# A change to a kernel

A Trainium2 kernel in raw Bass. Each change is traced through the code before it is run; then its result is given, and at the end why.

## The inputs

From the reference program:

~~~python
kernel_name = 'mk_decoder_postln_d2_seqx_r8_528cd2'
~~~

The reference program's inputs, by name, type and shape:

~~~text
x: float32 [16, 64, 128]
ctx_1024: float32 [16, 64, 128]
L0_attn_qkv_w: float32 [128, 384]
L0_attn_qkv_b: float32 [384]
L0_attn_out_w: float32 [128, 128]
L0_attn_out_b: float32 [128]
L0_attn_g_attn: float32 [128]
L0_attn_b_attn: float32 [128]
L0_attn_g1: float32 [128]
L0_attn_b1: float32 [128]
L0_attn_g2: float32 [128]
L0_attn_b2: float32 [128]
L0_attn_w_ctx: float32 [128, 128]
L0_attn_w_x: float32 [128, 128]
L0_attn_b_inl: float32 [128]
L0_attn_ff_w1: float32 [128, 512]
L0_attn_ff_b1: float32 [512]
L0_attn_ff_w2: float32 [512, 128]
L0_attn_ff_b2: float32 [128]
L0_xattn_Wq: float32 [128, 128]
L0_xattn_Wkv: float32 [128, 16]
L0_xattn_Wo: float32 [128, 128]
L0_ffn_w1: float32 [512, 128]
L0_ffn_conv_w: float32 [512, 1, 3]
L0_ffn_conv_b: float32 [512]
L0_ffn_w2: float32 [128, 512]
L1_attn_w_qkv: float32 [16, 3, 128, 64]
L1_attn_w_o: float32 [1024, 128]
L1_xattn_w_q: float32 [128, 128]
L1_xattn_w_k: float32 [128, 128]
L1_xattn_w_v: float32 [128, 128]
L1_xattn_w_o: float32 [128, 128]
L1_ffn_wq: float32 [128, 128]
L1_ffn_wk: float32 [128, 128]
L1_ffn_wv: float32 [128, 128]
L1_ffn_wo: float32 [128, 128]
L1_ffn_w_router: float32 [128, 8]
L1_ffn_wg: float32 [8, 128, 384]
L1_ffn_wu: float32 [8, 128, 384]
L1_ffn_wd: float32 [8, 384, 128]
L1_ffn_g1: float32 [128]
L1_ffn_g2: float32 [128]
~~~

## The kernel

This version passes the check below. Parts that the changes do not touch are left out, as marked.

~~~python
from contextlib import ExitStack, contextmanager
import numpy as np
import concourse.bass as bass
from concourse import mybir
F32 = mybir.dt.float32
BF16 = mybir.dt.bfloat16
F32R = mybir.dt.float32r
U32 = mybir.dt.uint32
ALU = mybir.AluOpType
ACT = mybir.ActivationFunctionType
AX = mybir.AxisListType.X
P = 128
B, S, D = 16, 64, 128
NTOK = B * S
NT = NTOK // P
HALF = NTOK // 2
TH = NT // 2
H, HD = 16, 8
FF = 512
NC = FF // P
NP1, N1 = 8, 64
NE, HID = 8, 384
HC = HID // P
NPAR = 14 + 2 * NC
ROUND = 1.5 * 2.0**23
# ... lines 26 to 29 left out
        self.current, self.past, self.stage, self.parts, self.block = [], [], 0, 0, None
    def sb(self, name, shape, dt=F32):
        self.buf[name] = self.stack.enter_context(self.nc.sbuf_tensor(name, [P, *shape], dt))
        return self.buf[name]
    def __getitem__(self, name):
        return self.buf[name]
def stage_semaphores(nc, ch, *names):
    sems = [nc.alloc_semaphore(f"{n}_{ch.stage}_{ch.parts}") for n in names]
    ch.parts += 1
    ch.current += sems
    return sems
# ... lines 41 to 49 left out
    ch.past, ch.current = ch.current, []
# ... lines 51 to 54 left out
        ch.block = block
        yield
        ch.block = None
    ch.past, ch.current = ch.past + ch.current, []
    ch.stage += 1
def half_ready(eng, after, half):
    if after is not None:
        eng.wait_ge(after[0], after[1] * (half + 1))
def tile_cols(t, n=P):
    return bass.ds(t * n, n)
def load_inputs(nc, ch, ins, cst):
# ... lines 66 to 84 left out
    later = [
# ... lines 86 to 105 left out
    for e in range(2):
        for n, name in enumerate(("L1_ffn_wg", "L1_ffn_wu")):
            later.append((ch["We"][:, e, n * HID:(n + 1) * HID], ins[name][e]))
        later.append((ch["Wd"][:, e, :, :], ins["L1_ffn_wd"][e].rearrange("(c p) d -> p c d", p=P)))
    with ExitStack() as st:
        loaded, small_done, ones_set, turned, kept = stage_semaphores(
            nc, ch, "loaded", "small_done", "ones_set", "turned", "kept")
        psum = ch["psum"]
        block = st.enter_context(stage_block(nc, ch))
        all_loaded = 16 * len(first)
        @block.sync
        def _(sp):
            for dst, src in first[0::2]:
                sp.dma_start(dst, src).then_inc(loaded, 16)
# ... lines 120 to 131 stand in the diff
                act.dma_start(dst, src).then_inc(loaded, 16)
            act.wait_ge(turned, 1)
            act.activation(ch["params"][:, :], psum[:, 6, 0:NPAR], ACT.Copy).then_inc(kept, 1)
            act.wait_ge(kept, 1)
        @block.vector
        def _(dve):
            dve.memset(ch["ones"][:, :], 1.0).then_inc(ones_set, 1)
            dve.wait_ge(ones_set, 1)
        @block.tensor
        def _(pe):
            pe.wait_ge(loaded, all_loaded)
            pe.transpose(psum[:, 6, 0:NPAR], prow[0:NPAR, :], ch["identf"][0:NPAR, 0:NPAR]).then_inc(turned, 1)
    return later
def norm(nc, ch, src, dst, featT=None, gain=None, shift=None, eps=1e-5, rms=False, out=None, after=None):
    psum, par = ch["psum"], ch["params"]
    with ExitStack() as st:
        def sb(n, shape):
            return st.enter_context(nc.sbuf_tensor(f"{n}_{ch.stage}_{ch.parts}", [P, *shape], F32))
        stats, mv, rstd, var = sb("stats", [NT, 6]), sb("mv", [NT, 2]), sb("rstd", [NT]), sb("var", [NT])
        stats_done, agg_done, var_done, root_done, normed, turned, feat_kept, stored = stage_semaphores(
            nc, ch, "stats_done", "agg_done", "var_done", "root_done", "normed", "turned", "feat_kept", "stored")
        block = st.enter_context(stage_block(nc, ch))
        @block.vector
        def _(dve):
            for half in range(2):
                tiles = range(half * TH, (half + 1) * TH)
                cols = slice(half * TH, (half + 1) * TH)
                half_ready(dve, after, half)
                for t in tiles:
                    dve.bn_stats(stats[:, t, :], src[:, t, :]).then_inc(stats_done, 1)
# ... lines 162 to 165 left out
                if rms:
                    dve.tensor_tensor(var[:, cols], mv[:, cols, 0], mv[:, cols, 0], ALU.mult).then_inc(var_done, 1)
                    dve.wait_ge(var_done, 2 * half + 1)
                    dve.scalar_tensor_tensor(out=var[:, cols], in0=var[:, cols], scalar=eps, in1=mv[:, cols, 1],
                                             op0=ALU.add, op1=ALU.add).then_inc(var_done, 1)
                else:
                    dve.tensor_scalar(var[:, cols], mv[:, cols, 1], eps, None, ALU.add).then_inc(var_done, 2)
            for half in range(2):
                dve.wait_ge(root_done, half + 1)
                for t in range(half * TH, (half + 1) * TH):
# ... lines 176 to 178 left out
                    else:
                        dve.tensor_scalar(dst[:, t, :], src[:, t, :], mv[:, t, 0:1], rstd[:, t:t + 1], ALU.subtract,
                                          ALU.mult).then_inc(normed, 1)
            dve.wait_ge(normed, NT)
        @block.gpsimd
        def _(pool):
            for half in range(2):
                cols = slice(half * TH, (half + 1) * TH)
                pool.wait_ge(var_done, 2 * half + 2)
                pool.tensor_tensor(rstd[:, cols], var[:, cols], ch["minus_half"][:, cols], ALU.pow)\
                    .then_inc(root_done, 1)
        if featT is not None:
            @block.tensor
            def _(pe):
                for half in range(2):
                    for i in range(TH):
                        t = half * TH + i
                        pe.wait_ge(normed, t + 1)
                        mm = pe.transpose(psum[:, 6 + half, i * P:(i + 1) * P], dst[:, t, :], ch["identf"][:, :])
                    mm.then_inc(turned, 1)
            @block.scalar
            def _(act):
                for half in range(2):
                    act.wait_ge(turned, half + 1)
                    cols = featT[:, half * HALF:(half + 1) * HALF]
                    scale = par[:, gain:gain + 1] if gain is not None else 1.0
                    bias = par[:, shift:shift + 1] if shift is not None else 0.0
                    act.activation(cols, psum[:, 6 + half, :], ACT.Identity, scale=scale, bias=bias)\
                        .then_inc(feat_kept, 1)
                act.wait_ge(feat_kept, 2)
        if out is not None:
            @block.sync
            def _(sp):
                rows = out.rearrange("(t b) s d -> (b s) t d", b=2)
                for half in range(2):
                    sp.wait_ge(normed, TH * (half + 1))
                    sp.dma_start(rows[:, half * TH:(half + 1) * TH, :], dst[:, half * TH:(half + 1) * TH, :])\
                        .then_inc(stored, 16)
                sp.wait_ge(stored, 32)
    return (normed, TH), (feat_kept, 1)
def small_qkv(nc, ch, wq, wk, wv, srcq, srckv, bias=False, rotated=None, after=None):
    psum, par = ch["psum"], ch["params"]
# ... lines 221 to 223 left out
    with ExitStack() as st:
        qk_done, qk_kept, v_done, v_kept, rot_done, rot_kept, mixed, mixed_k = stage_semaphores(
            nc, ch, "qk_done", "qk_kept", "v_done", "v_kept", "rot_done", "rot_kept", "mixed", "mixed_k")
        block = st.enter_context(stage_block(nc, ch))
        order = (0, 1) if srcq is srckv else (1, 0)
        def four(pe, weights, done, free=None):
            for n, m in enumerate(order):
                src = srcq if m == 0 else srckv
# ... lines 232 to 241 left out
        def _(pe):
            four(pe, (wq, wk), qk_done)
            for half in range(2):
                for i in range(TH):
                    mm = pe.matmul(psum[:, 4 + half, i * P:(i + 1) * P], srckv[:, tile_cols(half * TH + i)], wv,
                                   start=True, stop=True)
                mm.then_inc(v_done, 1)
            if rotated is not None:
                four(pe, rotated, rot_done, qk_kept)
        @block.scalar
        def _(act):
            for at, n in enumerate((2 * order[0], 2 * order[0] + 1, 2 * order[1], 2 * order[1] + 1)):
                act.wait_ge(qk_done, at + 1)
                act.activation(QK[n // 2][:, n % 2, :], psum[:, n, :], ACT.Identity,
                               bias=par[:, 10 + n:11 + n] if bias else 0.0).then_inc(qk_kept, 1)
            if rotated is not None:
                for n in range(4):
                    act.wait_ge(rot_done, n + 1)
                    act.activation(ch["rot"][:, n, :], psum[:, n, :], ACT.Copy).then_inc(rot_kept, 1)
                act.wait_ge(rot_kept, 4)
            act.wait_ge(qk_kept, 4)
        @block.vector
        def _(dve):
# ... lines 265 to 269 left out
                    dve.tensor_tensor(v, p, ch["rows"][:, 0, :].unsqueeze(1).to_broadcast([P, TH, D]), ALU.add)\
# ... lines 271 to 273 left out
            if rotated is not None:
                for n in range(4):
# ... lines 276 to 282 left out
                    dve.tensor_tensor(x, x, r, ALU.add).then_inc(mixed, 1)
# ... lines 284 to 287 left out
            def _(pool):
                for n in range(4):
                    r = ch["rot"][:, n, :].rearrange("p (t s) -> p t s", s=S)
                    pool.wait_ge(rot_kept, n + 1)
                    pool.tensor_tensor(r, r, ch["sin"][:, :].unsqueeze(1).to_broadcast([P, NT, S]), ALU.mult)\
                        .then_inc(mixed_k, 1)
def small_attention(nc, ch, causal=False, zero_keys=0, loads=()):
    psum = ch["psum"]
    scale = float(HD) ** -0.5
    Qd, Kx, Vd, Pr, Pn, PT, mx, den, rden = (ch[n] for n in ("Qd", "Kx", "Vd", "Pr", "Pn", "PT", "mx", "den", "rden"))
    pad, AT = ch["pad"], ch["AT"]
    with ExitStack() as st:
        (keys_spread, query_placed, scores_done, max_done, pad_max, centred, exp_done, pad_done, sum_done, sum_pad,
         inverse_done, probs_done, turned, turned_kept, values_placed, pv_done, out_kept, arrived) = stage_semaphores(
# ... lines 302 to 304 left out
        block = st.enter_context(stage_block(nc, ch))
# ... lines 306 to 315 left out
        if loads:
            @block.sync
            def _(sp):
                for dst, src in loads:
                    sp.dma_start(dst, src).then_inc(arrived, 16)
                sp.wait_ge(arrived, 16 * len(loads))
        @block.gpsimd
        def _(pool):
            def spread_keys(t, s):
                pool.wait_ge(scores_done, t + 1)
                k = ch["KP"][:, :, tile_cols(t, S)]
                pool.tensor_tensor(Kx[:, s, :, :, :], k.unsqueeze(2).to_broadcast([P, 2, 8, S]),
                                   ch["head_of"][:, :].unsqueeze(1).unsqueeze(3).to_broadcast([P, 2, 8, S]),
                                   ALU.mult).then_inc(keys_spread, 1)
            def normalise(t, s):
                pool.wait_ge(inverse_done, t + 1)
                pool.wait_ge(turned, t + 1)
                pool.tensor_tensor(Pn[:, s, :, :], Pr[:, s, :, :],
                                   rden[:, s, :].unsqueeze(2).to_broadcast([P, H, S]), ALU.mult)\
                    .then_inc(probs_done, 1)
            def before():
                pool.sem_inc(probs_done, 2)
                spread_keys(0, 0)
# ... lines 339 to 347 stand in the diff
            def place_query(t, s):
                act.wait_ge(scores_done, t + 1)
                for b in range(2):
                    rows = slice(64 * b, 64 * b + 64)
                    act.activation(Qd[rows, s, :, 64 * b:64 * b + 64], ch["QP"][rows, :, tile_cols(t, S)], ACT.Copy)\
                        .then_inc(query_placed, 1)
            def place_values(t, s):
                act.wait_ge(pv_done, t + 1)
                for b in range(2):
                    for odd in range(2):
                        src = ch["V"][64 * b:64 * b + 64, bass.ds(t, 1), :].rearrange(
                            "p a (g m o d) -> p (a g) m o d", g=4, m=2, o=2)[:, :, :, odd, :]
                        dst = Vd[64 * odd:64 * odd + 64, s, b, :, :].rearrange("p g (a d) -> p g a d", d=HD)
                        act.activation(dst[:, :, odd:odd + 7:6, :], src, ACT.Copy).then_inc(values_placed, 1)
            def exponentials(t, s):
                act.wait_ge(centred, t + 3)
                act.activation(Pr[:, s, :, :], Pr[:, s, :, :], ACT.Exp, scale=scale).then_inc(exp_done, 1)
                if zero_keys:
                    act.activation(pad[:, s, :], mx[:, s, :], ACT.Exp, scale=-scale).then_inc(pad_done, 1)
            def keep_turned(t, s):
                act.wait_ge(turned, t + 3)
                act.wait_ge(pv_done, t + 1)
                for m in range(2):
                    act.activation(PT[:, s, 4 * m:4 * m + 4, :].rearrange("p h q -> p (h q)"), psum[:, 4 + m, :],
                                   ACT.Copy).then_inc(turned_kept, 1)
            def keep_out(t, s):
                act.wait_ge(pv_done, t + 3)
                act.activation(AT[:, tile_cols(t)], psum[:, 6 + s, 0:P], ACT.Copy).then_inc(out_kept, 1)
# ... lines 376 to 397 left out
        def _(dve):
            def scores_of(s):
                return psum[:, 2 * s:2 * s + 2, :].rearrange("p a (h k) -> p (a h) k", k=S)
            def find_max(t, s):
                dve.wait_ge(scores_done, t + 3)
                dve.tensor_reduce(mx[:, s, :], scores_of(s), AX, ALU.max).then_inc(max_done, 1)
# ... lines 404 to 477 left out
def project_add(nc, ch, wo, dst, adds, featT=None, feat_bias=None):
    psum, AT = ch["psum"], ch["AT"]
    with ExitStack() as st:
        proj_done, added, feat_done, feat_kept = stage_semaphores(nc, ch, "proj_done", "added", "feat_done",
                                                                  "feat_kept")
        block = st.enter_context(stage_block(nc, ch))
        @block.tensor
        def _(pe):
            for half in range(2):
                for i in range(TH):
                    mm = pe.matmul(psum[:, half, i * P:(i + 1) * P], AT[:, tile_cols(half * TH + i)], wo,
                                   start=True, stop=True)
                mm.then_inc(proj_done, 1)
            if featT is not None:
                for half in range(2):
                    pe.matmul(psum[:, 2 + half, :], wo, AT[:, half * HALF:(half + 1) * HALF], start=True, stop=True)\
                        .then_inc(feat_done, 1)
        @block.vector
        def _(dve):
            n = 0
            for half in range(2):
                dve.wait_ge(proj_done, half + 1)
                cols = slice(half * TH, (half + 1) * TH)
# ... lines 501 to 511 left out
            def _(act):
                for half in range(2):
                    act.wait_ge(feat_done, half + 1)
                    act.activation(featT[:, half * HALF:(half + 1) * HALF], psum[:, 2 + half, :], ACT.Identity,
                                   bias=ch["params"][:, feat_bias:feat_bias + 1]).then_inc(feat_kept, 1)
                act.wait_ge(feat_kept, 2)
    return added, len(adds)
def inner_steps(nc, ch, steps=8, dt=0.1):
    psum, xs, ctx = ch["psum"], ch["XT"], ch["LT"]
# ... lines 521 to 527 left out
        block = st.enter_context(stage_block(nc, ch))
# ... lines 529 to 531 left out
        def _(pe):
            with pe.Fori(0, steps) as i:
                for h in range(2):
                    pe.wait_ge(tanh_done[h], i + 1)
                    pe.matmul(psum[:, h, :], ch["wctx"][:, :], half_of(ctx, h), start=True, stop=False)
                    pe.wait_ge(state_done[h], i + 1)
                    pe.matmul(psum[:, h, :], ch["wx"][:, :], half_of(xs, h), start=False, stop=True)\
                        .then_inc(pre_done[h], 1)
# ... lines 540 to 588 left out
def turn_add(nc, ch, featT, dst, add):
    psum = ch["psum"]
    with ExitStack() as st:
        turned, added = stage_semaphores(nc, ch, "turned", "added")
        block = st.enter_context(stage_block(nc, ch))
        @block.tensor
        def _(pe):
            for half in range(2):
                for i in range(TH):
                    mm = pe.transpose(psum[:, half, i * P:(i + 1) * P], featT[:, tile_cols(half * TH + i)],
                                      ch["identf"][:, :])
                mm.then_inc(turned, 1)
        @block.vector
        def _(dve):
            for half in range(2):
                dve.wait_ge(turned, half + 1)
                cols = slice(half * TH, (half + 1) * TH)
                dve.tensor_tensor(dst[:, cols, :], psum[:, half, :].rearrange("p (t d) -> p t d", d=D),
                                  add[:, cols, :], ALU.add).then_inc(added, 1)
            dve.wait_ge(added, 2)
    return added, 1
def gelu_mlp(nc, ch, x0, x2, dst):
    psum, XT = ch["psum"], ch["XT"]
    with ExitStack() as st:
        hidden = st.enter_context(nc.sbuf_tensor("hidden", [P, NC, NTOK], F32))
        up_done, gelu_done, down_done, rest_done, added = stage_semaphores(
# ... lines 615 to 618 left out
        block = st.enter_context(stage_block(nc, ch))
        @block.tensor
        def _(pe):
# ... lines 622 to 650 left out
            for m in range(2):
                for c in range(NC):
                    at = m * FF // 2 + c * 64
# ... lines 654 to 659 left out
        def _(act):
            def gelu(half):
                for c in range(NC):
                    act.wait_ge(up_done, half * NC + c + 1)
                    act.activation(hidden[:, c, half * HALF:(half + 1) * HALF], psum[:, c, :], ACT.Gelu,
                                   bias=ch["params"][:, 14 + c:15 + c]).then_inc(gelu_done, 1)
# ... lines 666 to 672 left out
            act.activation(ch["yw"][:, :], psum[:, 6, :], ACT.Copy).then_inc(ready, 1)
# ... lines 674 to 678 left out
        def _(dve):
# ... lines 680 to 683 left out
            dve.tensor_tensor(dst[:, :, :], x0[:, :, :], x2[:, :, :], ALU.add).then_inc(rest_done, 1)
            dve.wait_ge(rest_done, 1)
            dve.tensor_tensor(dst[:, :, :], dst[:, :, :], ch["rows"][:, 2, :].unsqueeze(1).to_broadcast([P, NT, D]),
                              ALU.add).then_inc(rest_done, 1)
            dve.wait_ge(total_done, 1)
            dve.tensor_scalar(ch["wmean"][:, :], psum[:, 5, 0:2], 1.0 / (FF * D), 1e-5, ALU.mult, ALU.max)\
                .then_inc(scaled, 1)
            dve.wait_ge(scaled, 1)
            dve.reciprocal(ch["winv"][:, :], ch["wmean"][:, :]).then_inc(scaled, 1)
            dve.wait_ge(scaled, 2)
            for m, w in enumerate((w1, w2)):
                dve.tensor_scalar(w, w, ch["winv"][:, m:m + 1], ROUND, ALU.mult, ALU.add).then_inc(scaled, 1)
                dve.wait_ge(scaled, 3 + 2 * m)
                dve.tensor_scalar(w, w, -ROUND, 1.0, ALU.add, ALU.min).then_inc(scaled, 1)
# ... lines 698 to 700 left out
            for half in range(2):
                dve.wait_ge(down_done, half + 1)
                cols = slice(half * TH, (half + 1) * TH)
                dve.tensor_tensor(dst[:, cols, :], psum[:, 4 + half, :].rearrange("p (t d) -> p t d", d=D),
                                  dst[:, cols, :], ALU.add).then_inc(added, 1)
            dve.wait_ge(added, 2)
        @block.gpsimd
        def _(pool):
            for m in range(2):
                pool.tensor_copy(ch["xwkr"][:, m, :].rearrange("p (h d) -> p h d", d=HD),
                                 ch["xwkv"][:, m * HD:(m + 1) * HD].unsqueeze(1).to_broadcast([P, H, HD]))\
                    .then_inc(prepared, 1)
            for m, w in enumerate(("mwq", "mwk")):
                src = ch[w][:, :].rearrange("p (h r d) -> p h r d", r=2, d=HD // 2)
                turned = ch["mrot"][:, m, :].rearrange("p (h r d) -> p h r d", r=2, d=HD // 2)
                pool.tensor_scalar(turned[:, :, 0, :], src[:, :, 1, :], -1.0, None, ALU.mult).then_inc(prepared, 1)
                pool.tensor_copy(turned[:, :, 1, :], src[:, :, 0, :]).then_inc(prepared, 1)
            for e in range(2):
                pool.tensor_copy(ch["WH"][:, e, :], ch["We"][:, e, :]).then_inc(w_high, 1)
                pool.wait_ge(w_high, e + 1)
# ... lines 721 to 758 stand in the diff
            def own(ins):
                nonlocal n
# ... lines 761 to 882 stand in the diff
    with ExitStack() as st:
        def sb(n, shape):
            return st.enter_context(nc.sbuf_tensor(n, [P, *shape], F32))
        W, Wo = sb("W", [2, 3, 2, N1]), sb("Wo", [2, D])
        QK, Vp, ctx = sb("QK", [2, 2, NTOK]), sb("Vp", [2, 2, NT, N1]), sb("ctx", [2, NTOK])
        loaded = stage_semaphores(nc, ch, "loaded0", "loaded1")
        loaded_out = stage_semaphores(nc, ch, "loaded_out0", "loaded_out1")
        (qk_done, qk_kept, v_done, v_kept, scores_done, max_done, centred, exp_done, sum_done, inverse_done,
         probs_done, turned, turned_kept, pv_done, ctx_kept, out_done, added) = stage_semaphores(
            nc, ch, "qk_done", "qk_kept", "v_done", "v_kept", "scores_done", "max_done", "centred", "exp_done",
            "sum_done", "inverse_done", "probs_done", "turned", "turned_kept", "pv_done", "ctx_kept", "out_done",
            "added")
        (waited,) = stage_semaphores(nc, ch, "waited")
        block = st.enter_context(stage_block(nc, ch))
# ... lines 897 to 919 left out
        def _(pe):
            def project(j, i, s):
                pe.wait_ge(loaded[s], 32 * i + 32)
                pe.wait_ge(ctx_kept, 2 * j + 2)
                for m in range(2):
                    for half in range(2):
                        pe.wait_ge(qk_kept, 4 * j + 2 * m + half + 3)
                        pe.matmul(psum[:, half, :], W[:, s, m, :, :].rearrange("p a n -> p (a n)"),
                                  XT[:, half * HALF:(half + 1) * HALF], start=True, stop=True).then_inc(qk_done, 1)
# ... lines 929 to 935 left out
            def scores(j, s):
# ... lines 937 to 939 left out
                for t in range(NT):
                    for b in range(2):
                        for par in range(2):
                            rows, cols = slice(64 * par, 64 * par + 64), slice(t * P + 64 * b, t * P + 64 * b + 64)
# ... lines 944 to 953 left out
            def values(j, s, ahead):
# ... lines 955 to 958 left out
                for t in range(NT):
                    for b in range(2):
                        for par in range(2):
                            rows = slice(64 * par, 64 * par + 64)
# ... lines 963 to 1034 left out
        def _(pool):
            def step(j, i, s, one, two):
                pool.wait_ge(inverse_done, j + 1)
                pool.tensor_tensor(Pr[:, s, :, :], Pr[:, s, :, :], rden[:, s, :].unsqueeze(2).to_broadcast([P, 16, S]),
                                   ALU.mult).then_inc(probs_done, 1)
            pairs(pool, lambda: None, step)
# ... lines 1041 to 1081 left out
def experts(nc, ch, wg, wu, wd, dst):
    psum, XT, comb = ch["psum"], ch["XT"], ch["comb"]
    W, Wd, WH, WL = ch["We"], ch["Wd"], ch["WH"], ch["WL"]
    with ExitStack() as st:
        def sb(n, shape, dt=F32):
            return st.enter_context(nc.sbuf_tensor(f"{n}_{ch.stage}", [P, *shape], dt))
        XH, XL = sb("XH", [NTOK], F32R), sb("XL", [NTOK], F32R)
        rows = (XH, XL)
        sg, prod = sb("sg", [HC, HALF]), sb("prod", [2, HC, HALF])
        prob, top, at, atf = sb("prob", [NT, NE]), sb("top", [NT, 8]), sb("at", [NT, 8], U32), sb("atf", [NT, 8])
        hi, total, pick, iota = sb("hi", [NT]), sb("total", [NT]), sb("pick", [2, NT, NE]), ch["iota8"]
        loaded = stage_semaphores(nc, ch, "loaded0", "loaded1")
        logits_done, chain, exp_done = stage_semaphores(nc, ch, "logits_done", "chain", "exp_done")
        w_high, w_low, x_high, x_low = stage_semaphores(nc, ch, "w_high", "w_low", "x_high", "x_low")
        gate_done, up_done, silu_done, prod_done, down_done, added = stage_semaphores(
            nc, ch, "gate_done", "up_done", "silu_done", "prod_done", "down_done", "added")
        block = st.enter_context(stage_block(nc, ch))
# ... lines 1099 to 1107 left out
        def _(sp):
            def load(e, s):
                for n, w in enumerate((wg, wu)):
                    sp.dma_start(W[:, s, n * HID:(n + 1) * HID].unsqueeze(1),
                                 w[bass.ds(e, 1)].rearrange("e d n -> d e n")).then_inc(loaded[s], 16)
                sp.dma_start(Wd[:, s, :, :], wd[bass.ds(e, 1)].rearrange("e (c p) d -> p (e c) d", p=P))\
                    .then_inc(loaded[s], 16)
            with sp.Fori(1, NE // 2) as i:
                for s in range(2):
                    sp.wait_ge(down_done, 4 * i + 2 * s)
                    load(2 * i + s, s)
        @block.gpsimd
        def _(pool):
            def split(i, s):
                pool.wait_ge(loaded[s], 48 * i)
                pool.tensor_tensor(WH[:, s, :], W[:, s, :], ch["ones"][:, 0:1].to_broadcast([P, 2 * HID]), ALU.mult).then_inc(w_high, 1)
                pool.wait_ge(w_high, 2 * i + s + 1)
                pool.tensor_tensor(WL[:, s, :], W[:, s, :], WH[:, s, :].bitcast(F32), ALU.subtract).then_inc(w_low, 1)
            pool.sem_inc(w_high, 2)
            pool.sem_inc(w_low, 2)
            with pool.Fori(1, NE // 2) as i:
                split(i, 0)
                split(i, 1)
# ... lines 1131 to 1165 left out
        def _(act):
# ... lines 1167 to 1171 left out
            for half in range(2):
                cols = slice(half * HALF, (half + 1) * HALF)
# ... lines 1174 to 1180 left out
        def _(dve):
# ... lines 1182 to 1188 left out
            def add(u, i, k):
# ... lines 1190 to 1192 left out
                for i4 in range(TH):
                    t = half * TH + i4
                    dve.scalar_tensor_tensor(out=dst[:, t, :], in0=psum[:, 6 + half, i4 * P:(i4 + 1) * P],
                                             scalar=comb[:, t, bass.ds(2 * i + k // 2, 1)], in1=dst[:, t, :],
                                             op0=ALU.mult, op1=ALU.add).then_inc(added, 1)
# ... lines 1198 to 1202 left out
            for half in range(2):
                cols = slice(half * HALF, (half + 1) * HALF)
                dve.wait_ge(x_high, half + 1)
                dve.tensor_tensor(XL[:, cols], XT[:, cols], XH[:, cols].bitcast(F32), ALU.subtract).then_inc(x_low, 1)
            n = 0
            def own(*ins):
                nonlocal n
                for x in ins:
                    x.then_inc(chain, 1)
                n += len(ins)
                dve.wait_ge(chain, n)
# ... lines 1214 to 1234 left out
            dve.sem_inc(added, 8)
            multiply(0, 0)
            units(dve, step)
def decoder(nc, ins, cst, out):
    with ExitStack() as stack:
        ch = Chip(nc, stack)
        ch.buf["psum"] = stack.enter_context(nc.psum_tensor("psum", [P, 8, 512], F32))
        for name in ("X", "A", "R"):
            ch.sb(name, [NT, D])
        for name in ("XT", "CT", "AT", "LT"):
            ch.sb(name, [NTOK])
        for name in ("QP", "KP"):
            ch.sb(name, [2, HALF])
        ch.sb("V", [NT, D])
        ch.sb("rot", [4, HALF])
        ch.sb("Kx", [2, 2, 8, S])
        ch.sb("Qd", [2, 2, P])
        ch.sb("Vd", [2, 2, 4, 64])
        ch.sb("Pr", [2, H, S])
        ch.sb("Pn", [2, H, S])
        ch.sb("PT", [2, 8, P])
# ... lines 1256 to 1261 stand in the diff
        ch.sb("causal", [S], BF16)
        ch.sb("causalf", [S])
        ch.sb("head_of", [8])
        ch.sb("iota8", [NE])
        ch.sb("cos", [S])
        ch.sb("sin", [S])
        ch.sb("wqkv0", [3 * D])
        for name in ("wo0", "wctx", "wx", "xwq", "xwo", "mwq", "mwk", "mwv", "mwo"):
            ch.sb(name, [D])
        ch.sb("xwkv", [2 * HD])
        ch.sb("C", [NT, D])
        ch.sb("We", [2, 2 * HID])
        ch.sb("Wd", [2, HC, D])
        ch.sb("WH", [2, 2 * HID], F32R)
# ... lines 1276 to 1283 left out
        ch.sb("convw", [NC, 3])
        ch.sb("absum", [2])
        ch.sb("wmean", [2])
# ... lines 1287 to 1292 left out
        ch.sb("rows", [3, D])
        ch.sb("prow", [P])
        ch.sb("params", [NPAR])
        X, R, A, XT, CT, LT = (ch[n] for n in ("X", "R", "A", "XT", "CT", "LT"))
        later_loads = load_inputs(nc, ch, ins, cst)
        w = ch["wqkv0"]
        with joined_stages(nc, ch):
            _, feat = norm(nc, ch, X, R, XT, gain=0, shift=1)
            small_qkv(nc, ch, w[:, 0:D], w[:, D:2 * D], w[:, 2 * D:3 * D], XT, XT, bias=True, after=feat)
        small_attention(nc, ch, causal=True, loads=later_loads)
        with joined_stages(nc, ch):
            rows = project_add(nc, ch, ch["wo0"][:, :], A, [X, ch["rows"][:, 1, :]], featT=LT, feat_bias=7)
            norm(nc, ch, A, R, XT, gain=2, shift=3, after=rows)
        inner_steps(nc, ch)
        with joined_stages(nc, ch):
            rows = turn_add(nc, ch, XT, A, A)
            norm(nc, ch, A, R, XT, gain=4, shift=5, after=rows)
        gelu_mlp(nc, ch, X, A, R)
        with joined_stages(nc, ch):
            _, feat = norm(nc, ch, R, X, XT)
            small_qkv(nc, ch, ch["xwq"][:, :], ch["xwkr"][:, 0, :], ch["xwkr"][:, 1, :], XT, CT, after=feat)
# ... lines 1314 to 1322 stand in the diff
            _, feat = norm(nc, ch, X, X, XT)
            small_qkv(nc, ch, yw[:, 0:D], yw[:, D:2 * D], yw[:, 2 * D:3 * D], XT, CT, after=feat)
        small_attention(nc, ch)
        with joined_stages(nc, ch):
            rows = project_add(nc, ch, yw[:, 3 * D:4 * D], R, [X])
            rows, _ = norm(nc, ch, R, X, after=rows)
            _, feat = norm(nc, ch, X, R, XT, gain=8, eps=1e-6, rms=True, after=rows)
            small_qkv(nc, ch, ch["mwq"][:, :], ch["mwk"][:, :], ch["mwv"][:, :], XT, XT,
                      rotated=(ch["mrot"][:, 0, :], ch["mrot"][:, 1, :]), after=feat)
        small_attention(nc, ch, causal=True)
        with joined_stages(nc, ch):
            rows = project_add(nc, ch, ch["mwo"][:, :], R, [X])
            norm(nc, ch, R, A, XT, gain=9, eps=1e-6, rms=True, after=rows)
        experts(nc, ch, ins["L1_ffn_wg"], ins["L1_ffn_wu"], ins["L1_ffn_wd"], R)
        with joined_stages(nc, ch):
            rows = sum_rows(nc, ch, R, X)
            norm(nc, ch, R, X, out=out, after=rows)
        nc.clear_and_free_semaphores(ch.past)
def sum_rows(nc, ch, dst, add):
    with ExitStack() as st:
        (added,) = stage_semaphores(nc, ch, "added")
        block = st.enter_context(stage_block(nc, ch))
        @block.vector
        def _(dve):
            for half in range(2):
                cols = slice(half * TH, (half + 1) * TH)
                dve.tensor_tensor(dst[:, cols, :], dst[:, cols, :], add[:, cols, :], ALU.add).then_inc(added, 1)
            dve.wait_ge(added, 2)
# ... lines 1351 to 1381 left out
~~~

## The check

Each version is built for the chip and then run in the instruction-level simulator with its race detector on. The run must end, and the outputs must be finite and agree with the reference within bounds. A version can fail by a data race, a semaphore race, a deadlock, NaN or inf, wrong values, a read of memory that it has not written, or a refusal by the build. The simulator fills memory that was never written with NaN and refuses most reads of bytes that still belong to an earlier tile. The race detector takes semaphore waits and drains, with what follows from them, as order. Queue order serves between TensorE's matmuls and transposes, except in the row-tile case below; on another engine it does not order a compute instruction's write after an earlier compute instruction's read, whatever the distance. It also counts as data races, when nothing orders them, two engines on one PSUM bank and 32-partition quadrant, reads included; two matmuls from different row tiles of one tiling mode into one bank and quadrant; and two Pool instructions in which different Q7 cores both read or both write the same 16 partitions, the cores being counted from each operand's start partition. A wait on an engine's compute instruction covers its earlier compute instructions. Most reads of SBUF or PSUM bytes last written under another tensor's name are refused, padding included.

## Change 1, to the kernel above

~~~diff
--- before.py
+++ after.py
@@ -120,12 +120,13 @@
         @block.gpsimd
         def _(pool):
             pool.memset(ch["minus_half"][:, :], -0.5).then_inc(small_done, 1)
+            pool.memset(ch["unround"][:, :], -ROUND).then_inc(small_done, 1)
             pool.memset(ch["Qd"][:, :, :, :], 0.0).then_inc(small_done, 1)
             pool.memset(ch["Vd"][:, :, :, :, :], 0.0).then_inc(small_done, 1)
             pool.wait_ge(loaded, all_loaded)
             pool.tensor_copy(ch["identb"][:, :], ch["identf"][:, :]).then_inc(small_done, 1)
             pool.tensor_copy(ch["causal"][:, :], ch["causalf"][:, :]).then_inc(small_done, 1)
-            pool.wait_ge(small_done, 5)
+            pool.wait_ge(small_done, 6)
         @block.scalar
         def _(act):
             for dst, src in first[1::2]:
@@ -339,9 +340,9 @@
                 spread_keys(1, 1)
                 spread_keys(2, 0)
             def step(t, s):
-                normalise(t, s)
                 if has(t, 3):
                     spread_keys(t + 3, 1 - s)
+                normalise(t, s)
             rounds(pool, before, step)
         @block.scalar
         def _(act):
@@ -721,38 +722,32 @@
                 pool.tensor_tensor(ch["WL"][:, e, :], ch["We"][:, e, :], ch["WH"][:, e, :].bitcast(F32), ALU.subtract)\
                     .then_inc(prepared, 1)
             pool.wait_ge(prepared, 8)
-def quantize(dve, chain, at, dst, src, tmp, scale, clipped=True):
-    dve.tensor_scalar(tmp, src, scale, ROUND, ALU.mult, ALU.add).then_inc(chain, 1)
-    dve.wait_ge(chain, at + 1)
-    dve.tensor_scalar(tmp, tmp, ROUND + 127.0, ROUND - 128.0, ALU.min, ALU.max).then_inc(chain, 1)
-    dve.wait_ge(chain, at + 2)
-    return dve.tensor_scalar(dst, tmp, -ROUND, None, ALU.add)
-def quantized_ffn(nc, ch, x, dst):
+def quantized_ffn(nc, ch, x, dst, after=None):
     psum, identf, identb = ch["psum"], ch["identf"], ch["identb"]
     wT = ch["wternT"]
     w1T, w2T = wT[:, 0, :], wT[:, 1, :].rearrange("p (c d) -> p c d", d=D)
     with ExitStack() as st:
         def sb(n, shape, dt=F32):
-            return st.enter_context(nc.sbuf_tensor(n, [P, *shape], dt))
+            return st.enter_context(nc.sbuf_tensor(f"{n}_{ch.stage}", [P, *shape], dt))
         xq, xqT = sb("xq", [NT, D], BF16), sb("xqT", [NTOK], BF16)
-        tmp, row_scale = sb("tmp", [NTOK]), sb("row_scale", [NTOK])
+        tmp, row_scale = sb("tmp", [NT, D]), sb("row_scale", [NTOK])
         amax, inv, back = sb("amax", [2, NT]), sb("inv", [2, NT]), sb("back", [2, NT])
-        grid, mix = sb("grid", [2, NTOK]), sb("mix", [NC, NTOK])
-        hq, hqT = sb("hq", [2, FF], BF16), sb("hqT", [2, FF], BF16)
-        htmp = sb("htmp", [2, FF])
-        (chain, x_quantized, x_turned, x_kept, rows_done, rows_kept, hid_done, grid_done, centre_done, conv_done,
-         silu_done, h_turned, h_quantized, hq_turned, hq_kept, down_done, added) = stage_semaphores(
-            nc, ch, "chain", "x_quantized", "x_turned", "x_kept", "rows_done", "rows_kept", "hid_done", "grid_done",
-            "centre_done", "conv_done", "silu_done", "h_turned", "h_quantized", "hq_turned", "hq_kept", "down_done",
-            "added")
+        grid, mix = sb("grid", [2, HALF]), sb("mix", [NC, NTOK])
+        htmp, hq, hqT = sb("htmp", [TH, FF]), sb("hq", [TH, FF], BF16), sb("hqT", [2, FF], BF16)
+        (chain, x_clipped, x_quantized, x_turned, x_kept, rows_done, rows_kept, hid_done, grid_done, centre_done,
+         left_done, conv_done, silu_done, h_turned, h_rounded, h_clipped, h_quantized, hq_turned, hq_kept, down_done,
+         added) = stage_semaphores(
+            nc, ch, "chain", "x_clipped", "x_quantized", "x_turned", "x_kept", "rows_done", "rows_kept", "hid_done",
+            "grid_done", "centre_done", "left_done", "conv_done", "silu_done", "h_turned", "h_rounded", "h_clipped",
+            "h_quantized", "hq_turned", "hq_kept", "down_done", "added")
         block = st.enter_context(stage_block(nc, ch))
         UNITS = 2 * NC
-        def seqs(a, c, half):
-            return a[:, c, half * HALF:(half + 1) * HALF].rearrange("p (b s) -> p b s", s=S)
-        def add_tile(dve, t):
-            dve.wait_ge(down_done, t + 1)
-            dve.scalar_tensor_tensor(out=dst[:, t, :], in0=psum[:, 6 + t % 2, 0:D], scalar=back[:, 1, t:t + 1],
-                                     in1=x[:, t, :], op0=ALU.mult, op1=ALU.add).then_inc(added, 1)
+        def hidden_bank(t):
+            return (2, 3, 4, 5, 0, 1, 4, 5)[t]
+        def seqs(half, c):
+            return mix[:, c, half * HALF:(half + 1) * HALF].rearrange("p (b s) -> p b s", s=S)
+        def taps(u):
+            return grid[:, u % 2, :].rearrange("p (b s) -> p b s", s=S)
         @block.vector
         def _(dve):
             n = 0
@@ -761,122 +756,169 @@
                 ins.then_inc(chain, 1)
                 n += 1
                 dve.wait_ge(chain, n)
+            def scales(m, cols):
+                own(dve.tensor_scalar(amax[:, m, cols], amax[:, m, cols], 1e-5, None, ALU.max))
+                own(dve.reciprocal(inv[:, m, cols], amax[:, m, cols]))
+                own(dve.tensor_scalar(inv[:, m, cols], inv[:, m, cols], 127.0, None, ALU.mult))
+                own(dve.tensor_scalar(back[:, m, cols], amax[:, m, cols], ch["wmean"][:, m:m + 1], 1.0 / 127.0, ALU.mult,
+                                      ALU.mult))
+            half_ready(dve, after, 1)
             own(dve.tensor_reduce(amax[:, 0, :], x[:, :, :], AX, ALU.max, apply_absolute_value=True))
-            own(dve.tensor_scalar(amax[:, 0, :], amax[:, 0, :], 1e-5, None, ALU.max))
-            own(dve.reciprocal(inv[:, 0, :], amax[:, 0, :]))
-            own(dve.tensor_scalar(inv[:, 0, :], inv[:, 0, :], 127.0, None, ALU.mult))
-            own(dve.tensor_scalar(back[:, 0, :], amax[:, 0, :], ch["wmean"][:, 0:1], 1.0 / 127.0, ALU.mult, ALU.mult))
-            for t in range(NT):
-                own(dve.tensor_scalar(tmp[:, tile_cols(t)], x[:, t, :], inv[:, 0, t:t + 1], ROUND, ALU.mult, ALU.add))
-            own(dve.tensor_scalar(tmp[:, :], tmp[:, :], ROUND + 127.0, ROUND - 128.0, ALU.min, ALU.max))
-            dve.tensor_scalar(xq[:, :, :].rearrange("p t d -> p (t d)"), tmp[:, :], -ROUND, None, ALU.add)\
-                .then_inc(x_quantized, 1)
+            scales(0, slice(0, NT))
+            for half in range(2):
+                for t in range(half * TH, (half + 1) * TH):
+                    dve.tensor_scalar(tmp[:, t, :], x[:, t, :], inv[:, 0, t:t + 1], ROUND, ALU.mult, ALU.add)\
+                        .then_inc(chain, 1)
+                n += TH
+                dve.wait_ge(chain, n)
+                cols = slice(half * TH, (half + 1) * TH)
+                dve.tensor_scalar(tmp[:, cols, :], tmp[:, cols, :], ROUND + 127.0, ROUND - 128.0, ALU.min, ALU.max)\
+                    .then_inc(x_clipped, 1)
             for u in range(UNITS):
-                c, half = divmod(u, 2)
-                dve.wait_ge(rows_kept, 2)
+                half, c = divmod(u, NC)
+                dve.wait_ge(rows_kept, half + 1)
                 dve.wait_ge(hid_done, u + 1)
                 if u >= 2:
                     dve.wait_ge(centre_done, u - 1)
-                cols = slice(half * HALF, (half + 1) * HALF)
-                dve.tensor_tensor(grid[:, u % 2, 0:HALF], psum[:, u % 2, :], row_scale[:, cols], ALU.mult)\
-                    .then_inc(grid_done, 1)
+                    dve.wait_ge(conv_done, u - 1)
+                dve.tensor_tensor(grid[:, u % 2, :], psum[:, u % 2, :], row_scale[:, half * HALF:(half + 1) * HALF],
+                                  ALU.mult).then_inc(grid_done, 1)
                 dve.wait_ge(grid_done, u + 1)
                 dve.wait_ge(centre_done, u + 1)
-                g = grid[:, u % 2, 0:HALF].rearrange("p (b s) -> p b s", s=S)
-                y = seqs(mix, c, half)
-                dve.scalar_tensor_tensor(out=y[:, :, 1:S], in0=g[:, :, 0:S - 1], scalar=ch["convw"][:, c, 0:1],
-                                         in1=y[:, :, 1:S], op0=ALU.mult, op1=ALU.add).then_inc(conv_done, 1)
-                dve.wait_ge(conv_done, 2 * u + 1)
-                dve.scalar_tensor_tensor(out=y[:, :, 0:S - 1], in0=g[:, :, 1:S], scalar=ch["convw"][:, c, 2:3],
-                                         in1=y[:, :, 0:S - 1], op0=ALU.mult, op1=ALU.add).then_inc(conv_done, 1)
+                y = seqs(half, c)
+                dve.scalar_tensor_tensor(out=y[:, :, 1:S], in0=taps(u)[:, :, 0:S - 1], scalar=ch["convw"][:, c, 0:1],
+                                         in1=y[:, :, 1:S], op0=ALU.mult, op1=ALU.add).then_inc(left_done, 1)
+            for half in range(2):
+                tiles, cols = range(half * TH, (half + 1) * TH), slice(half * TH, (half + 1) * TH)
+                for t in tiles:
+                    dve.wait_ge(h_turned, t + 1)
+                    dve.tensor_reduce(amax[:, 1, t:t + 1], psum[:, hidden_bank(t), :], AX, ALU.max,
+                                      apply_absolute_value=True).then_inc(chain, 1)
+                n += TH
+                dve.wait_ge(chain, n)
+                scales(1, cols)
+                for t in tiles:
+                    if half:
+                        dve.wait_ge(h_quantized, t - TH + 1)
+                    dve.tensor_scalar(htmp[:, t % TH, :], psum[:, hidden_bank(t), :], inv[:, 1, t:t + 1], ROUND,
+                                      ALU.mult, ALU.add).then_inc(h_rounded, 1)
             for t in range(NT):
-                s = t % 2
-                dve.wait_ge(h_turned, t + 1)
-                own(dve.tensor_reduce(amax[:, 1, t:t + 1], psum[:, 2 + s, :], AX, ALU.max, apply_absolute_value=True))
-                own(dve.tensor_scalar(amax[:, 1, t:t + 1], amax[:, 1, t:t + 1], 1e-5, None, ALU.max))
-                own(dve.reciprocal(inv[:, 1, t:t + 1], amax[:, 1, t:t + 1]))
-                own(dve.tensor_scalar(inv[:, 1, t:t + 1], inv[:, 1, t:t + 1], 127.0, None, ALU.mult))
-                own(dve.tensor_scalar(back[:, 1, t:t + 1], amax[:, 1, t:t + 1], ch["wmean"][:, 1:2], 1.0 / 127.0,
-                                      ALU.mult, ALU.mult))
-                quantize(dve, chain, n, hq[:, s, :], psum[:, 2 + s, :], htmp[:, s, :], inv[:, 1, t:t + 1])\
-                    .then_inc(h_quantized, 1)
-                n += 2
-                if t:
-                    add_tile(dve, t - 1)
-            add_tile(dve, NT - 1)
+                dve.wait_ge(down_done, t + 1)
+                dve.scalar_tensor_tensor(out=dst[:, t, :], in0=psum[:, 2 + t // TH, tile_cols(t % TH)],
+                                         scalar=back[:, 1, t:t + 1], in1=x[:, t, :], op0=ALU.mult, op1=ALU.add)\
+                    .then_inc(added, 1)
             dve.wait_ge(added, NT)
+        @block.gpsimd
+        def _(pool):
+            for u in range(UNITS):
+                half, c = divmod(u, NC)
+                pool.wait_ge(left_done, u + 1)
+                y = seqs(half, c)
+                pool.scalar_tensor_tensor(out=y[:, :, 0:S - 1], in0=taps(u)[:, :, 1:S], scalar=ch["convw"][:, c, 2:3],
+                                          in1=y[:, :, 0:S - 1], op0=ALU.mult, op1=ALU.add).then_inc(conv_done, 1)
+            for t in range(NT):
+                pool.wait_ge(h_rounded, t + 1)
+                pool.tensor_scalar(htmp[:, t % TH, :], htmp[:, t % TH, :], ROUND + 127.0, ROUND - 128.0, ALU.min,
+                                   ALU.max).then_inc(h_clipped, 1)
         @block.scalar
         def _(act):
-            act.wait_ge(x_turned, 1)
-            act.activation(xqT[:, :], psum[:, 4, :].bitcast(BF16), ACT.Copy).then_inc(x_kept, 1)
-            for half in range(2):
+            for half in range(2):
+                cols = slice(half * TH, (half + 1) * TH)
+                act.wait_ge(x_clipped, half + 1)
+                act.activation(xq[:, cols, :], tmp[:, cols, :], ACT.Identity, bias=ch["unround"][:, :])\
+                    .then_inc(x_quantized, 1)
+            for half in range(2):
+                cols = slice(half * HALF, (half + 1) * HALF)
                 act.wait_ge(rows_done, half + 1)
-                act.activation(row_scale[:, half * HALF:(half + 1) * HALF], psum[:, 6 + half, :], ACT.Copy)\
-                    .then_inc(rows_kept, 1)
+                act.activation(row_scale[:, cols], psum[:, 6 + half, :], ACT.Copy).then_inc(rows_kept, 1)
+                act.wait_ge(x_turned, half + 1)
+                act.activation(xqT[:, cols], psum[:, 4 + half, 0:HALF // 2].bitcast(BF16), ACT.Copy).then_inc(x_kept, 1)
             def silu(u):
-                c, half = divmod(u, 2)
-                act.wait_ge(conv_done, 2 * u + 2)
-                a = mix[:, c, half * HALF:(half + 1) * HALF]
-                act.activation(a, a, ACT.Silu).then_inc(silu_done, 1)
+                half, c = divmod(u, NC)
+                act.wait_ge(conv_done, u + 1)
+                act.activation(seqs(half, c), seqs(half, c), ACT.Silu).then_inc(silu_done, 1)
             for u in range(UNITS):
-                c, half = divmod(u, 2)
+                half, c = divmod(u, NC)
                 act.wait_ge(grid_done, u + 1)
-                act.activation(mix[:, c, half * HALF:(half + 1) * HALF], grid[:, u % 2, 0:HALF], ACT.Identity,
-                               scale=ch["convw"][:, c, 1:2], bias=ch["params"][:, 14 + NC + c:15 + NC + c]).then_inc(centre_done, 1)
-                if u:
-                    silu(u - 1)
+                act.activation(seqs(half, c), taps(u), ACT.Identity, scale=ch["convw"][:, c, 1:2],
+                               bias=ch["params"][:, 14 + NC + c:15 + NC + c]).then_inc(centre_done, 1)
+                if u >= 2:
+                    silu(u - 2)
+            silu(UNITS - 2)
             silu(UNITS - 1)
-            for t in range(NT):
+            def keep(t):
                 act.wait_ge(hq_turned, t + 1)
                 if t >= 2:
                     act.wait_ge(down_done, t - 1)
-                act.activation(hqT[:, t % 2, :], psum[:, 4 + t % 2, 0:FF // 2].bitcast(BF16), ACT.Copy)\
+                act.activation(hqT[:, t % 2, :], psum[:, 6 + t % 2, 0:FF // 2].bitcast(BF16), ACT.Copy)\
                     .then_inc(hq_kept, 1)
+            for t in range(NT):
+                act.wait_ge(h_clipped, t + 1)
+                if t >= TH:
+                    act.wait_ge(hq_turned, t - TH + 1)
+                act.activation(hq[:, t % TH, :], htmp[:, t % TH, :], ACT.Identity, bias=ch["unround"][:, :])\
+                    .then_inc(h_quantized, 1)
+                if t:
+                    keep(t - 1)
+            keep(NT - 1)
         @block.tensor
         def _(pe):
-            pe.wait_ge(x_quantized, 1)
-            for t in range(NT):
-                mm = pe.transpose(psum[:, 4, t * 64:(t + 1) * 64].bitcast(BF16), xq[:, t, :], identb[:, :])
-            mm.then_inc(x_turned, 1)
+            pe.wait_ge(chain, 5)
             for half in range(2):
                 for i in range(TH):
                     t = half * TH + i
                     mm = pe.matmul(psum[:, 6 + half, i * P:(i + 1) * P], back[:, 0, t:t + 1].to_broadcast([P, P]),
                                    identf[:, :], start=True, stop=True)
                 mm.then_inc(rows_done, 1)
-            pe.wait_ge(x_kept, 1)
+            for half in range(2):
+                pe.wait_ge(x_quantized, half + 1)
+                for i in range(TH):
+                    mm = pe.transpose(psum[:, 4 + half, i * 64:(i + 1) * 64].bitcast(BF16), xq[:, half * TH + i, :],
+                                      identb[:, :])
+                mm.then_inc(x_turned, 1)
+            def turn_hidden(t):
+                pe.wait_ge(silu_done, NC if t < TH else UNITS)
+                if t < TH:
+                    pe.wait_ge(x_kept, 2)
+                else:
+                    pe.wait_ge(grid_done, UNITS)
+                    pe.wait_ge(h_rounded, TH)
+                for c in range(NC):
+                    mm = pe.transpose(psum[:, hidden_bank(t), c * P:(c + 1) * P], mix[:, c, tile_cols(t)], identf[:, :])
+                mm.then_inc(h_turned, 1)
             for u in range(UNITS):
-                c, half = divmod(u, 2)
+                half, c = divmod(u, NC)
+                pe.wait_ge(x_kept, half + 1)
                 if u >= 2:
                     pe.wait_ge(grid_done, u - 1)
                 pe.matmul(psum[:, u % 2, :], w1T[:, c * P:(c + 1) * P], xqT[:, half * HALF:(half + 1) * HALF],
                           start=True, stop=True).then_inc(hid_done, 1)
-            def turn_hidden(t):
-                pe.wait_ge(silu_done, UNITS - 1 if t < TH else UNITS)
-                if t >= 2:
-                    pe.wait_ge(h_quantized, t - 1)
-                for c in range(NC):
-                    mm = pe.transpose(psum[:, 2 + t % 2, c * P:(c + 1) * P], mix[:, c, tile_cols(t)], identf[:, :])
-                mm.then_inc(h_turned, 1)
-            turn_hidden(0)
-            for t in range(NT):
-                if t + 1 < NT:
-                    turn_hidden(t + 1)
+            for t in range(TH):
+                turn_hidden(t)
+            def turn_rows(t):
                 pe.wait_ge(h_quantized, t + 1)
-                pe.wait_ge(rows_kept, 2)
                 if t >= 2:
                     pe.wait_ge(hq_kept, t - 1)
                 for c in range(NC):
-                    mm = pe.transpose(psum[:, 4 + t % 2, c * 64:(c + 1) * 64].bitcast(BF16),
-                                      hq[:, t % 2, c * P:(c + 1) * P], identb[:, :])
+                    mm = pe.transpose(psum[:, 6 + t % 2, c * 64:(c + 1) * 64].bitcast(BF16),
+                                      hq[:, t % TH, c * P:(c + 1) * P], identb[:, :])
                 mm.then_inc(hq_turned, 1)
+            for t in range(NT):
+                if t == 1:
+                    for later in range(TH, NT):
+                        turn_hidden(later)
+                if t == 0:
+                    pe.wait_ge(rows_kept, 2)
+                    turn_rows(t)
+                if t + 1 < NT:
+                    turn_rows(t + 1)
                 pe.wait_ge(hq_kept, t + 1)
-                if t >= 2:
-                    pe.wait_ge(added, t - 1)
+                pe.wait_ge(h_rounded, TH)
                 for c in range(NC):
-                    mm = pe.matmul(psum[:, 6 + t % 2, 0:D], hqT[:, t % 2, c * P:(c + 1) * P], w2T[:, c, :],
-                                   start=(c == 0), stop=(c == NC - 1))
+                    mm = pe.matmul(psum[:, 2 + t // TH, tile_cols(t % TH)], hqT[:, t % 2, c * P:(c + 1) * P],
+                                   w2T[:, c, :], start=(c == 0), stop=(c == NC - 1))
                 mm.then_inc(down_done, 1)
+    return added, TH
 def wide_attention(nc, ch, w_qkv, w_o, dst):
     psum, XT = ch["psum"], ch["XT"]
     Pr, PT, mx, den, rden = (ch[n] for n in ("Pr", "PT", "mx", "den", "rden"))
@@ -1256,6 +1298,7 @@
         for name in ("mx", "den", "rden", "pad"):
             ch.sb(name, [2, H])
         ch.sb("minus_half", [NT])
+        ch.sb("unround", [1])
         ch.sb("identf", [P])
         ch.sb("identb", [P], BF16)
         ch.sb("ones", [P])
@@ -1314,9 +1357,9 @@
         small_attention(nc, ch, zero_keys=2 * S)
         with joined_stages(nc, ch):
             rows = project_add(nc, ch, ch["xwo"][:, :], R, [X])
-            norm(nc, ch, R, X, after=rows)
-        quantized_ffn(nc, ch, X, R)
-        norm(nc, ch, R, X, XT)
+            rows, _ = norm(nc, ch, R, X, after=rows)
+            rows = quantized_ffn(nc, ch, X, R, after=rows)
+            norm(nc, ch, R, X, XT, after=rows)
         wide_attention(nc, ch, ins["L1_attn_w_qkv"], ins["L1_attn_w_o"], X)
         yw = ch["yw"]
         with joined_stages(nc, ch):
~~~

### Trace

1. Hunks in order.
 - `load_inputs`: Pool memset of `unround`; final `small_done` wait 5 -> 6.
 - `small_attention`: Pool does `spread_keys(t + 3, 1 - s)` before `normalise(t, s)`.
 - `quantized_ffn`: `quantize` is gone; `after` is added; new buffer shapes; semaphores x_clipped, left_done, h_rounded and h_clipped.
 - DVE: x per half, units half-major, hidden tiles in `hidden_bank(t)` = 2,3,4,5,0,1,4,5, and adds from bank `2 + t // TH`.
 - New Pool block: right tap and hidden clip. ACT does the un-rounding and the copies. PE is reordered.
 - `decoder`: `unround` [1]; the FFN and both neighbouring norms share one joined stage.

2. `small_done`: minus_half, unround, Qd, Vd, identb and causal make 6, which matches the wait. `unround` [P,1] fp32 holds -12582912, written under its own name in the first stage and read only in the FFN. Closed.

3. Does spreading first block Pool? `spread_keys(t+3)` waits `scores_done >= t+4`. `find_max(t)` waits t+3, so t+4 means scores(t+1). At t=0 that is scores(1), whose keys were spread in `before`. At a middle trip t=3, scores(4) uses keys spread at step 1. A deadlock would need PE to put scores(t+1) behind the turn of t. The PE body is left out, so no finding rests on it. The order of keys_spread increments is unchanged.

4. Shared bytes in the joined stage. If the norm's stats/mv/rstd/var (192+64+32+32 = 320 B) are reused by `xq` (2048 B), ACT writes `xq` after `x_clipped`. DVE got there past `wait_ge(normed, NT)`, and Pool's read of `var` precedes `root_done`, on which DVE waited. On the way out, the next norm's `bn_stats` follows DVE waits on `down_done`, which cover PE's reads of `xq`. Closed. `f"{n}_{ch.stage}"` keeps names apart. Growth is 4096+2048 for htmp/hq, less 4096 for grid: 2 KiB, small.

5. x path. `own` brings n to 1, and `scales` to 5; PE's `wait_ge(chain, 5)` is met by the write of `back[:, 0]`. Half 0: four roundings, n=9, waited, clip, `x_clipped` 1. Half 1: n=13, `x_clipped` 2. ACT writes xq halves; PE turns them into banks 4 and 5; ACT copies 256 fp32 words as 512 bf16. Rows go to banks 6 and 7, each copied only after its own `rows_done`. The operation -ROUND + value is exact, and integers up to 128 in magnitude fit bf16. Closed.

6. Units. u=0: bank 0, grid slot 0, centre on ACT, left on DVE after `centre_done` 1, right on Pool after `left_done` 1, silu after `conv_done` 1. u=2 rewrites grid slot 0: waits `centre_done` 1 (ACT read) and `conv_done` 1 (Pool read, and through left_done the DVE read). PE's matmul u=2 waits `grid_done` 1. u=7 waits `centre_done` 6 and `conv_done` 6. ACT runs centre(2) before silu(0), and grid(2) needs only conv(0): no cycle. Pool touches SBUF only, so the ban on GpSimd in PSUM is not met. The Trainium skill does not list a Pool scalar_tensor_tensor restriction.

7. Hidden tiles, first half. `turn_hidden(0..3)` wait `silu_done` 4 (units 0-3, all of half 0) and `x_kept` 2, which frees banks 4 and 5. DVE reduces (n 13 -> 17), scales (21), rounds to htmp 0..3: `h_rounded` 4. Pool clips, ACT makes hq.
 PE t=0: `turn_rows(0)` into bank 6, `turn_rows(1)` into bank 7, then `h_rounded` 4, and matmul(0) into bank 2 columns 0-127. All DVE reads of banks 2-5 are finished there. Closed.

8. Second half. PE t=1 runs `turn_hidden(4..7)` into banks 0,1,4,5 after `silu_done` 8, `grid_done` 8 and `h_rounded` 4: all free. DVE rounds t=4 after `h_quantized` 1, t=7 after 4: htmp slots are free. ACT hq(4) waits `hq_turned` 1. keep(2) waits `down_done` 1, freeing hqT slot 0; `turn_rows(2)` waits `hq_kept` 1, freeing bank 6.
 Cycle test: hq(4) needs h_clipped 5, which needs h_turned 8, issued at PE t=1, which, besides the counts just named, needs h_quantized 2 and hq_kept 1. `turn_rows(4)` at PE t=3 waits `h_quantized` 5, reachable after keep(2). No deadlock.

9. Down projection against the adds. PE at t writes `psum[:, 2 + t // TH, tile_cols(t % TH)]`: t=0..3 all in bank 2, t=4..7 all in bank 3. DVE reads `psum[:, 2 + t // TH, ...]` after `dve.wait_ge(down_done, t + 1)`. Question: what keeps add(4) on bank 3 apart from matmul(5) on bank 3?
 Before matmul(5) PE waits: `turn_rows(6)` on `h_quantized` 7 and `hq_kept` 5, then `hq_kept` 6 and `h_rounded` 4. keep(5) on ACT waits `hq_turned` 6 and `down_done` 4. None of these follows an `added` increment; at most they reach DVE's `h_rounded` 7, earlier than add(0).
 In the other direction, add(4) requires `down_done` 5, which covers matmul(4) only. Its earlier DVE waits reach `h_turned` 8 and `h_quantized` 4, both before matmul(5).
 So DVE reading bank 3 columns 0-127 and PE writing bank 3 columns 128-255 are unordered, over all four quadrants.

10. The same holds in bank 2: add(0) waits `down_done` 1, while matmul(1), (2) and (3) write bank 2 with no wait on DVE's adds. `h_quantized` 4 implies keep(1) on ACT, hence `hq_turned` 2, not `down_done` 2. In bank 2 the adds start late, after rounding 7, yet no wait makes matmul(3) precede add(0). Disjoint columns do not help: the Trainium skill's page on PSUM says that different addresses in one bank and quadrant still collide, and that bank accesses must be semaphore-guarded by bank and quadrant.
 Removed waits: the old PE loop had `pe.wait_ge(added, t - 1)` with banks `6 + t % 2`, so neighbouring tiles lay in different banks. Both protections went together.

11. Values there: each group of four matmuls starts and stops before the next group starts, so clearing the bank's bits loses no partial sum. The following norm's `half_ready` waits `added` 4 and 8, matching `(added, TH)`. Its transposes into banks 6 and 7 come after `added` 8, hence after all keeps.

12. Weighing: operands, counts, slots and order of progress hold in the printed lines. The fault is the unordered PE write and DVE read in one bank, in bank 2 for add(0..2) and in bank 3 for add(4..6). No wait orders them on any schedule, and no other fault precedes it. The forecast is a data race by PSUM bank conflict.

Verdict before the run: it fails with a data race (chance of passing: 6 in 100).

### Result

The version was refused by the build.

~~~text
ValueError: I-2436: Engine Pool is invalid for TensorScalarPtr instruction. Must be DVE. A scalar_tensor_tensor runs only on the Vector engine (DVE), and the compiler refuses the program. Use nc.vector.scalar_tensor_tensor
  line 1422, in kernel: decoder(nc, ins, cst, out)
  line 1361, in decoder: rows = quantized_ffn(nc, ch, X, R, after=rows)
  line 811, in quantized_ffn: @block.gpsimd
  line 817, in _: pool.scalar_tensor_tensor(out=y[:, :, 0:S - 1], in0=taps(u)[:, :, 1:S], scalar=ch["convw"][:, c, 2:3],
~~~

## Trying a fix

The build names its rule outright: Engine Pool is invalid for TensorScalarPtr, and `scalar_tensor_tensor` runs only on DVE. The refused line is the new right tap in the FFN's Pool block; step 6 passed it and missed the restriction. Pool already runs `tensor_tensor` with broadcast operands in `small_qkv`, so the tap can stay there as two such instructions. The product can overwrite `taps(u)[:, :, 1:S]`: `left_done` u + 1 follows DVE's left read and its wait for `centre_done` u + 1, so nobody else still needs it. The sum then needs a wait on the product, and `conv_done` must count two per unit: DVE waits 2 * (u - 1), ACT 2 * u + 2. Steps 9 and 10 found a second fault, in banks 2 and 3. An add must wait for all four tiles of its bank, `down_done` 4 or 8.

~~~diff
--- before.py
+++ after.py
@@ -781,5 +781,5 @@
                 if u >= 2:
                     dve.wait_ge(centre_done, u - 1)
-                    dve.wait_ge(conv_done, u - 1)
+                    dve.wait_ge(conv_done, 2 * (u - 1))
                 dve.tensor_tensor(grid[:, u % 2, :], psum[:, u % 2, :], row_scale[:, half * HALF:(half + 1) * HALF],
                                   ALU.mult).then_inc(grid_done, 1)
@@ -804,5 +804,5 @@
                                       ALU.mult, ALU.add).then_inc(h_rounded, 1)
             for t in range(NT):
-                dve.wait_ge(down_done, t + 1)
+                dve.wait_ge(down_done, TH * (t // TH + 1))
                 dve.scalar_tensor_tensor(out=dst[:, t, :], in0=psum[:, 2 + t // TH, tile_cols(t % TH)],
                                          scalar=back[:, 1, t:t + 1], in1=x[:, t, :], op0=ALU.mult, op1=ALU.add)\
@@ -815,6 +815,9 @@
                 pool.wait_ge(left_done, u + 1)
                 y = seqs(half, c)
-                pool.scalar_tensor_tensor(out=y[:, :, 0:S - 1], in0=taps(u)[:, :, 1:S], scalar=ch["convw"][:, c, 2:3],
-                                          in1=y[:, :, 0:S - 1], op0=ALU.mult, op1=ALU.add).then_inc(conv_done, 1)
+                g = taps(u)[:, :, 1:S]
+                pool.tensor_tensor(g, g, ch["convw"][:, c, 2:3].unsqueeze(1).to_broadcast([P, HALF // S, S - 1]),
+                                   ALU.mult).then_inc(conv_done, 1)
+                pool.wait_ge(conv_done, 2 * u + 1)
+                pool.tensor_tensor(y[:, :, 0:S - 1], g, y[:, :, 0:S - 1], ALU.add).then_inc(conv_done, 1)
             for t in range(NT):
                 pool.wait_ge(h_rounded, t + 1)
@@ -836,5 +839,5 @@
             def silu(u):
                 half, c = divmod(u, NC)
-                act.wait_ge(conv_done, u + 1)
+                act.wait_ge(conv_done, 2 * u + 2)
                 act.activation(seqs(half, c), seqs(half, c), ACT.Silu).then_inc(silu_done, 1)
             for u in range(UNITS):
~~~

Pool now issues only `tensor_tensor` for the tap, and grid slot u % 2 is rewritten only after `conv_done` 2 * (u - 1). Adds on bank 2 follow its last matmul, adds on bank 3 follow `down_done` 8, and PE waits on no add, so no cycle arises. Buffers and semaphores are unchanged in number. Remaining risks are the two-op clip on Pool, the left-out order in `small_attention`, and another fault behind the refusal; a pass is likely. Chance of passing: 80 in 100.

The patched version passed the check.

The run confirms a build with the right tap as two Pool `tensor_tensor` instructions, and no race under the new waits; the patched version was not run on a chip. It cures the refusal and keeps the tap on Pool. The add wait holds each add back until the last matmul of its bank; it was not tested alone. "An add must wait for all four tiles" is too strong: matmul(t + 1) could wait for add(t).

## Why change 1 failed

The deciding rule is that a `scalar_tensor_tensor` is built for the Vector engine alone; it comes from the build's message. Before the change both taps were `dve.scalar_tensor_tensor`, which kept it. The rule for the PSUM conflict was kept there by banks `6 + t % 2` together with `pe.wait_ge(added, t - 1)`. The refused build never examined that conflict.

On a chip. The build refuses this version, so no program exists and nothing reaches a chip.

The trace in hindsight. Step 6 went wrong. It had the Pool instruction in hand and took the lack of a known ban as permission; beyond that, only PSUM access was tested. The printed code gave a warning though not the rule: every other printed `scalar_tensor_tensor` is on `dve`, and this change is the first to move one to Pool. With the build's engine rule known, the call alone decides the case.

Step 12's "no other fault precedes it" fell with step 6, since a refusal by the build comes before any race.

Steps 9 and 10 named a second fault, supported by the skill page on PSUM, but no run showed it by itself. The patched version does not have it: add(0) to add(3) wait for `down_done` 4 and add(4) to add(7) for `down_done` 8, so each bank's last matmul is finished before its first add reads. While bank 2 is read, the down matmuls that may still run write bank 3.

To carry over. When a change moves an instruction to another engine, check that the build accepts that instruction on that engine before tracing its order; a `scalar_tensor_tensor` must stay on DVE.
